# A change to a kernel

A Trainium2 kernel in raw Bass. Each change is traced through the code before it is run; then its result is given, and at the end why.

## The inputs

From the reference program:

~~~python
kernel_name = 'mk_seq_preln_d1_jaxref_r8_f91847'
_drawn_inputs = setup_inputs
def setup_inputs(seed: int=0):
    np.random.seed(seed)
    _w = jnp.asarray
    def _L0_attn_setup():
        import jax, jax.numpy as jnp
        import numpy as np
        H = 8
        LN_EPS = 1e-05
        key = jax.random.key(seed)
        ks = jax.random.split(key, 4)
        B, S, D = (4, 256, 128)
        x = jax.random.normal(ks[0], (B, S, D), dtype=jnp.float32)
        sc = 1.0 / np.sqrt(D)
        Wq = jax.random.normal(ks[1], (D, D), dtype=jnp.float32) * sc
        Wk = jax.random.normal(ks[2], (D, D), dtype=jnp.float32) * sc
        Wv = jax.random.normal(ks[3], (D, D * H), dtype=jnp.float32) * sc
        return {'x': x, 'Wq': Wq, 'bq': jnp.zeros((D,), jnp.float32), 'Wk': Wk, 'bk': jnp.zeros((D,), jnp.float32), 'Wv': Wv, 'bv': jnp.zeros((D * H,), jnp.float32), 'gamma': jnp.ones((D,), jnp.float32), 'beta': jnp.zeros((D,), jnp.float32)}
    _L0_attn_in = _L0_attn_setup()
    def _L0_ffn_setup():
        import jax, jax.numpy as jnp
        import numpy as np
        E = 8
        TOP_K = 2
        D = 128
        DFF = 4 * D
        key = jax.random.key(seed)
        ks = jax.random.split(key, 6)
        b, s = (4, 128)
        x = jax.random.normal(ks[0], (b, s, D), dtype=jnp.float32)
        centroids = jax.random.normal(ks[1], (E, D), dtype=jnp.float32)
        W1 = jax.random.normal(ks[2], (E, D, DFF), dtype=jnp.float32) * (1.0 / np.sqrt(D))
        b1 = jax.random.normal(ks[3], (E, DFF), dtype=jnp.float32) * 0.01
        W2 = jax.random.normal(ks[4], (E, DFF, D), dtype=jnp.float32) * (1.0 / np.sqrt(DFF))
        b2 = jax.random.normal(ks[5], (E, D), dtype=jnp.float32) * 0.01
        return {'x': x, 'centroids': centroids, 'W1': W1, 'b1': b1, 'W2': W2, 'b2': b2}
    _L0_ffn_in = _L0_ffn_setup()
    _d = {'L0_attn_x': _L0_attn_in['x'], 'L0_attn_Wq': _L0_attn_in['Wq'], 'L0_attn_bq': _L0_attn_in['bq'], 'L0_attn_Wk': _L0_attn_in['Wk'], 'L0_attn_bk': _L0_attn_in['bk'], 'L0_attn_Wv': _L0_attn_in['Wv'], 'L0_attn_bv': _L0_attn_in['bv'], 'L0_attn_gamma': _L0_attn_in['gamma'], 'L0_attn_beta': _L0_attn_in['beta'], 'L0_ffn_centroids': _L0_ffn_in['centroids'], 'L0_ffn_W1': _L0_ffn_in['W1'], 'L0_ffn_b1': _L0_ffn_in['b1'], 'L0_ffn_W2': _L0_ffn_in['W2'], 'L0_ffn_b2': _L0_ffn_in['b2']}
    _x0 = _d['L0_attn_x']
    _d['L0_attn_x'] = jax.random.normal(jax.random.fold_in(jax.random.key(seed), 1), (32, 256, 128), dtype=_x0.dtype)
    del _x0
    return _d
def setup_inputs(seed=0):
    import zlib
    import numpy as np
    out = dict(_drawn_inputs(seed))
    spreads = {'L0_attn_bq': (0.0, 0.1),
     'L0_attn_bk': (0.0, 0.8),
     'L0_attn_bv': (0.0, 0.1),
     'L0_attn_gamma': (1.0, 0.2),
     'L0_attn_beta': (0.0, 0.1)}
    factors = {'L0_ffn_b1': 8.0, 'L0_ffn_b2': 8.0}
    for name, (base, spread) in spreads.items():
        noise = np.random.default_rng([zlib.crc32(name.encode()), seed]).standard_normal(out[name].shape)
        drawn = base * np.exp(spread * noise) if base else spread * noise
        out[name] = jnp.asarray(drawn.astype(out[name].dtype))
    for name, factor in factors.items():
        out[name] = (out[name] * factor).astype(out[name].dtype)
    return out
~~~

## The kernel

This version passes the check below. Parts that the changes do not touch are left out, as marked.

~~~python
from contextlib import ExitStack
import concourse.bass as bass
from concourse import mybir
ALU = mybir.AluOpType
ACT = mybir.ActivationFunctionType
AX = mybir.AxisListType
F32 = mybir.dt.float32
F32R = mybir.dt.float32r
BF16 = mybir.dt.bfloat16
I32 = mybir.dt.int32
P = 128
B, S, D = 32, 256, 128
H = 8
DK = D // H
EPS = 1e-5
TILES = B * S // P
PAIR = 2
RING = 4
M_ROW = 96
E = 8
DFF = 4 * D
FC = DFF // P
TOP_K = 2
SLOTS = 512
ROWS = B * S
REGION = ROWS + SLOTS
FFN_TILES = (ROWS * TOP_K + E * (SLOTS - 1)) // SLOTS
WIDTH = D + 2
def build(nc, x_in, Wq, bq, Wk, bk, Wv, bv, gamma, beta, cent, W1, b1, W2, b2, out):
    with ExitStack() as ctx:
        def sb(name, shape, dt=F32):
            return ctx.enter_context(nc.sbuf_tensor(name, shape, dt))
        def sem(name):
            return ctx.enter_context(nc.semaphore(name))
# ... lines 35 to 70 left out
        var2 = sb("var2", [P, 4])
        rstd2 = sb("rstd2", [P, 4])
        y_row = [[sb(f"y_row{n}_{k}", [P, 4, WIDTH]) for k in range(TOP_K)] for n in range(2)]
        yT = sb("yT", [P, 512])
        cent_raw = sb("cent_raw", [E, D])
        centT = sb("centT", [P, E])
        expn = sb("expn", [P, 4, E])
        den = sb("den", [P, 4, E])
        sig = sb("sig", [P, 4, E])
        sig2 = sb("sig2", [P, 4, E])
        eq = sb("eq", [P, 4, E])
        key = sb("key", [P, 4, E])
        chosen = [sb(f"chosen{k}", [P, 4, E]) for k in range(TOP_K)]
        gate = [sb(f"gate{k}", [P, 4]) for k in range(TOP_K)]
        best = [sb(f"best{k}", [P, 4]) for k in range(TOP_K)]
        gate_sum = sb("gate_sum", [P, 4])
        gate_rcp = sb("gate_rcp", [P, 4])
        picked = sb("picked", [P, 5, E], BF16)
        before = sb("before", [P, P], BF16)
        ones_bf = sb("ones_bf", [P, P], BF16)
        fill = sb("fill", [P, E])
        slot_all = sb("slot_all", [P, 4, E])
        slot_sel = [sb(f"slot_sel{k}", [P, 4, E]) for k in range(TOP_K)]
        slot_f = sb("slot_f", [P, TOP_K, 4])
        slot_idx = [sb(f"slot_idx{n}", [P, TOP_K, 4], I32) for n in range(2)]
        e_desc_i = sb("e_desc_i", [P, E], I32)
        e_desc = sb("e_desc", [P, E])
        region_i = sb("region_i", [P, E], I32)
        region = sb("region", [P, E])
        token_i = sb("token_i", [P, 4], I32)
        token = sb("token", [P, 4])
        total = sb("total", [P, E])
        tiles_i = sb("tiles_i", [P, 2, E], I32)
        tiles_f = sb("tiles_f", [P, E])
        tiles_end = sb("tiles_end", [P, E])
        ones_e = sb("ones_e", [P, E])
        tile_i = sb("tile_i", [P, FFN_TILES], I32)
        tile_n = sb("tile_n", [P, FFN_TILES])
        passed = sb("passed", [P, FFN_TILES, E])
        passed_end = sb("passed_end", [P, FFN_TILES, E])
        tile_e = sb("tile_e", [P, FFN_TILES])
        tile_start = sb("tile_start", [P, FFN_TILES])
        tile_k = sb("tile_k", [P, FFN_TILES])
        tile_row = sb("tile_row", [P, FFN_TILES])
        table = sb("table", [P, FFN_TILES, 2], I32)
        pad_start = sb("pad_start", [P, E], I32)
        pad_rows = sb("pad_rows", [P, SLOTS // P, WIDTH])
        slots = nc.dram_tensor("slots", (E * REGION + SLOTS, WIDTH), F32).ap()
        b_all = sb("b_all", [P, E, FC + 1])
        b_cur = [sb(f"b_cur{n}", [P, FC + 1]) for n in range(4)]
        y_tile = [sb(f"y_tile{n}", [P, SLOTS // P, WIDTH]) for n in range(4)]
        ps_max = [ctx.enter_context(nc.psum_tensor(f"ps_max{n}", [P, 2, S], F32)) for n in range(2)]
        ps_st = [ctx.enter_context(nc.psum_tensor(f"ps_st{n}", [P, 2, 2, S], F32)) for n in range(2)]
        ps_av = ctx.enter_context(nc.psum_tensor("ps_av", [P, 2, S], F32))
        ps_misc = ctx.enter_context(nc.psum_tensor("ps_misc", [P, 512], F32))
        w_loaded = sem("w_loaded")
        w_ready = sem("w_ready")
        const_ready = sem("const_ready")
        zeros_ready = sem("zeros_ready")
        kzeros_ready = sem("kzeros_ready")
        ones_ready = sem("ones_ready")
        x_loaded = [sem(f"x_loaded{n}") for n in range(2)]
        bn_ready = sem("bn_ready")
        mv_ready = sem("mv_ready")
        var_ready = sem("var_ready")
        rstd_ready = sem("rstd_ready")
        z_ready = sem("z_ready")
        zT_ready = sem("zT_ready")
        xnT_ready = sem("xnT_ready")
        q_proj, k_proj, v_proj = sem("q_proj"), sem("k_proj"), sem("v_proj")
        q_hi_ready, q_lo_ready = sem("q_hi_ready"), sem("q_lo_ready")
        k_hi_ready, k_lo_ready = sem("k_hi_ready"), sem("k_lo_ready")
        v_ready = sem("v_ready")
        stack_placed = [sem(f"stack_placed{n}") for n in range(RING)]
        m_placed = [sem(f"m_placed{n}") for n in range(RING)]
        smax_ready = sem("smax_ready")
        smax_reduced = sem("smax_reduced")
        maxT_ready = sem("maxT_ready")
        neg_maxT_ready = sem("neg_maxT_ready")
        st_ready = sem("st_ready")
        exp_done = sem("exp_done")
        av_done = sem("av_done")
        att_ready = sem("att_ready")
        rden_ready = sem("rden_ready")
        att_n_ready = sem("att_n_ready")
        x1_ready = sem("x1_ready")
        stored = sem("stored")
        x1_stored = sem("x1_stored")
        b_loaded = sem("b_loaded")
        tabling, table_ready = sem("tabling"), sem("table_ready")
        padded = sem("padded")
        y_loaded = [sem(f"y_loaded{n}") for n in range(4)]
        w1_loaded = [sem(f"w1_loaded{n}") for n in range(2)]
        w2_loaded = [sem(f"w2_loaded{n}") for n in range(2)]
        w1_hi_ready, w1_lo_ready = sem("w1_hi_ready"), sem("w1_lo_ready")
        w2_hi_ready, w2_lo_ready = sem("w2_hi_ready"), sem("w2_lo_ready")
        b_ready = sem("b_ready")
        yT2_psum, y_hi_ready, y_lo_ready = sem("yT2_psum"), sem("y_hi_ready"), sem("y_lo_ready")
        h_psum, h_f32_ready, h_hi_ready, h_lo_ready = sem("h_psum"), sem("h_f32_ready"), sem("h_hi_ready"), sem("h_lo_ready")
        o_psum, oT_ready, o_tok_psum, res_ready = sem("o_psum"), sem("oT_ready"), sem("o_tok_psum"), sem("res_ready")
        added = [sem(f"added{n}") for n in range(2)]
        cent_loaded = sem("cent_loaded")
        centT_psum, centT_ready = sem("centT_psum"), sem("centT_ready")
        iota_ready = sem("iota_ready")
        floats_ready = sem("floats_ready")
        route_const = sem("route_const")
        bn2_ready, mv2_ready = sem("bn2_ready"), sem("mv2_ready")
        var2_ready, rstd2_ready = sem("var2_ready"), sem("rstd2_ready")
        y_ready, y_copied = sem("y_ready"), sem("y_copied")
        yT_psum, yT_ready = sem("yT_psum"), sem("yT_ready")
        logits_ready, expn_ready = sem("logits_ready"), sem("expn_ready")
        gating = sem("gating")
        picked_ready = sem("picked_ready")
        rank_ready = sem("rank_ready")
        filled, slots_known = sem("filled"), sem("slots_known")
        scattered = [[sem(f"scattered{n}_{k}") for k in range(TOP_K)] for n in range(2)]
        N_W = 8 * 16
        GATING = 26
        def wait(eng, s, value):
            if not isinstance(value, int) or value > 0:
                eng.wait_ge(s, value)
        class Period:
            def __init__(self, i, r):
                self.i, self.r, self.fixed = i, r, isinstance(i, int)
                self.odd = r % 2 == 1
            def batch(self, lag):
                o = self.r - lag
                b = self.i * 4 + o
                if self.fixed and not 0 <= b < B:
                    return None
                return b, self.i + o // 4, o % 4
            def pair(self, lead):
                o = self.r + lead
                assert o % 2 == 0
                n = self.i * 2 + o // 2
                if self.fixed and not 0 <= n < B // 2:
                    return None
                return n, (o // 2) % 2
        def same_parity(t, lead):
            return t.i + (t.r + lead) // 4
        def periods(eng, body):
            for j in range(-3, 12):
                body(Period(j // 4, j % 4))
            with eng.Fori(3, 7) as i:
                for r in range(4):
                    body(Period(i, r))
            for j in range(28, 42):
                body(Period(j // 4, j % 4))
        def cols(t, first, count):
            pattern = "p h t s -> p (h t s)" if len(t.shape) == 4 else "p h s -> p (h s)"
            return t[:].rearrange(pattern)[:, first * 512:(first + count) * 512]
        w1_raw = [cols(probs[0], n, 1) for n in range(2)]
# ... lines 223 to 239 left out
            def __init__(self, i, r):
                self.i, self.r, self.fixed = i, r, isinstance(i, int)
            def tile(self, lead):
                o = self.r + lead
                n = self.i * 4 + o
                if self.fixed and not 0 <= n < FFN_TILES:
                    return None
                return n, self.i + o // 4, o % 4
        def steps(eng, body):
            last = (FFN_TILES - 3) // 4
            for t in range(-2, 4):
                body(Step(t // 4, t % 4))
            with eng.Fori(1, last) as i:
                for r in range(4):
                    body(Step(i, r))
            for t in range(4 * last, FFN_TILES + 2):
                body(Step(t // 4, t % 4))
        def since(n, back):
            return not isinstance(n, int) or n >= back
        def loads(i, r, ring):
            return 16 * (i + 1) if ring == 4 else 16 * (i * 2 + r // 2 + 1)
        block = ctx.enter_context(nc.Block())
        @block.sync
        def _(sp):
            xt = x_in.rearrange("b (c p) d -> p (b c) d", p=P)
            out_t = out.rearrange("b (c p) d -> p (b c) d", p=P)
            def load_x(n, par):
                sp.dma_start(X1[:, bass.ds(n * 4, 4), :], xt[:, bass.ds(n * 4, 4), :]).then_inc(x_loaded[par], 16)
            load_x(0, 0)
            sp.dma_start(gamma_c[:], gamma.rearrange("(p o) -> p o", o=1)).then_inc(w_loaded, 16)
# ... lines 270 to 277 left out
            def body(t):
# ... lines 279 to 298 left out
                if nb:
                    b = nb[0]
                    wait(sp, x1_ready, b + 1)
                    sp.dma_start(out_t[:, bass.ds(b * 2, 2), :], X1[:, bass.ds(b * 2, 2), :]).then_inc(x1_stored, 16)
            sp.dma_start(cent_raw[:], cent).then_inc(cent_loaded, 16)
            for f in range(FC):
# ... lines 305 to 317 left out
            for e in range(E):
                start = sp.value_load(pad_start[0:1, e:e + 1], min_val=e * REGION, max_val=e * REGION + ROWS)
                sp.dma_start(slots[bass.ds(start, SLOTS), :].rearrange("(c p) w -> p c w", p=P),
                             pad_rows[:]).then_inc(padded, 16)
            def load(t):
                if t.tile(2):
                    n, i, r = t.tile(2)
                    e = sp.value_load(table[0:1, bass.ds(n, 1), 1:2].rearrange("p a b -> p (a b)"), min_val=0, max_val=E - 1)
                    if since(n, 2):
                        sp.wait_ge(w1_lo_ready, n - 1)
                    sp.dma_start(w1_raw[r % 2], W1[bass.ds(e, 1), :, :].rearrange("e d f -> d (e f)")).then_inc(w1_loaded[r % 2], 16)
                if t.tile(1):
                    n, i, r = t.tile(1)
                    e = sp.value_load(table[0:1, bass.ds(n, 1), 1:2].rearrange("p a b -> p (a b)"), min_val=0, max_val=E - 1)
                    row = sp.value_load(table[0:1, bass.ds(n, 1), 0:1].rearrange("p a b -> p (a b)"), min_val=0, max_val=E * REGION)
                    if since(n, 2):
                        sp.wait_ge(w2_lo_ready, n - 1)
                    sp.dma_start(w2_raw[r % 2].rearrange("p (f d) -> p f d", f=FC),
                                 W2[bass.ds(e, 1), :, :].rearrange("e (f p) d -> p (e f) d", p=P)).then_inc(w2_loaded[r % 2], 16)
                    if not since(n, 1):
                        sp.wait_ge(padded, 16 * (E + 1))
                    if since(n, 4):
                        sp.wait_ge(added[r % 2], 64 * (i * 2 + r // 2 - 1))
                    sp.dma_start(y_tile[r][:], slots[bass.ds(row, SLOTS), :].rearrange("(c p) w -> p c w", p=P)).then_inc(y_loaded[r], 16)
            steps(sp, load)
        @block.gpsimd
        def _(pool):
            pool.memset(minus_half[:], -0.5).then_inc(const_ready, 1)
            pool.memset(ident[:], 0.0).then_inc(const_ready, 1)
            for n in range(RING):
                pool.memset(k_stack[n][:].bitcast(F32), 0.0)
            for n in range(2):
                last = pool.memset(v_aug[n][:], 0.0)
            last.then_inc(kzeros_ready, 1)
            pool.wait_ge(kzeros_ready, 1)
            for n in range(RING):
                last = pool.memset(k_stack[n][M_ROW:M_ROW + 1, :, :].bitcast(F32), 1.0)
            last.then_inc(kzeros_ready, 1)
            pool.wait_ge(kzeros_ready, 2)
            for n in range(2):
                last = pool.memset(v_aug[n][:, :, :, DK:DK + 1], 1.0)
            last.then_inc(ones_ready, 1)
            pool.iota(e_desc_i[:], pattern=[[-1, E]], base=E, channel_multiplier=0).then_inc(iota_ready, 1)
            pool.iota(region_i[:], pattern=[[REGION, E]], base=0, channel_multiplier=0).then_inc(iota_ready, 1)
            pool.iota(token_i[:], pattern=[[P, 4]], base=0, channel_multiplier=1).then_inc(iota_ready, 1)
            pool.iota(tile_i[:], pattern=[[1, FFN_TILES]], base=0, channel_multiplier=0).then_inc(iota_ready, 1)
            pool.memset(ones_bf[:], 1.0).then_inc(route_const, 1)
            pool.memset(ones_e[:], 1.0).then_inc(route_const, 1)
            pool.memset(picked[:], 0.0).then_inc(route_const, 1)
            pool.memset(pad_rows[:], 0.0).then_inc(route_const, 1)
            pool.wait_ge(route_const, 4)
            pool.affine_select(out=before[:], in_=ones_bf[:], compare_op=ALU.is_gt, fill=0.0, base=0,
                               pattern=[[1, P]], channel_multiplier=-1).then_inc(route_const, 1)
            pool.memset(pad_rows[:, :, D + 1].bitcast(I32), 2 * ROWS).then_inc(route_const, 1)
            pool.wait_ge(const_ready, 2)
            pool.affine_select(out=ident[:], in_=ident[:], compare_op=ALU.not_equal, fill=1.0, base=0,
                               pattern=[[-1, P]], channel_multiplier=1).then_inc(const_ready, 1)
            def body(t):
                if t.odd:
                    p = t.pair(3)
                    if p:
                        n = p[0]
                        wait(pool, var_ready, n + 1)
                        wait(pool, z_ready, n)
                        pool.tensor_tensor(rstd[:], var_e[:], minus_half[:], ALU.pow).then_inc(rstd_ready, 1)
                k, pr = (1, t.pair(-11)) if t.odd else (0, t.pair(-10))
                if pr:
                    wait(pool, slots_known, pr[0] + 1)
                nb = t.batch(3)
                if nb:
                    b, bi, slot = nb
                    par = slot % 2
                    wait(pool, rden_ready, b + 1)
                    pool.tensor_tensor(att_n[par][:], att[par][:, :, :, 0:DK],
                                       rden[par][:].unsqueeze(3).to_broadcast([P, 2, 8, DK]),
                                       ALU.mult).then_inc(att_n_ready, 1)
                    wait(pool, att_n_ready, b + 1)
                    xs = X1[:, bass.ds(b * 2, 2), :]
                    pool.tensor_tensor(xs, xs, att_n[par][:].rearrange("p g m d -> p g (m d)"),
                                       ALU.add).then_inc(x1_ready, 1)
                if pr:
                    n, par_s = pr
                    for c in range(4):
                        pool.indirect_dma_start(slots, bass.IndirectOffsetOnAxis(slot_idx[par_s][:, k, c:c + 1], 0),
                                                y_row[par_s][k][:, c, :], None).then_inc(scattered[par_s][k], 16)
                p = t.pair(-5) if t.odd else None
                if p:
                    n = p[0]
                    wait(pool, var2_ready, n + 1)
                    wait(pool, y_ready, n)
                    pool.tensor_tensor(rstd2[:], var2[:], minus_half[:], ALU.pow).then_inc(rstd2_ready, 1)
            periods(pool, body)
            out_rows = out.rearrange("b s d -> (b s) d")
            pool.wait_ge(table_ready, 1)
            last_row = pool.to_reg(ROWS - 1)
            def expert(t):
                if t.tile(1):
                    n, i, r = t.tile(1)
                    e = pool.value_load(table[0:1, bass.ds(n, 1), 1:2].rearrange("p a b -> p (a b)"), min_val=0, max_val=E - 1)
                    if since(n, 4):
                        pool.wait_ge(oT_ready, n - 3)
                    pool.wait_ge(b_loaded, 16 * (FC + 1))
                    pool.tensor_copy(b_cur[r][:], b_all[:, bass.ds(e, 1), :].rearrange("p a b -> p (a b)")).then_inc(b_ready, 1)
                if t.tile(-2):
                    n, i, r = t.tile(-2)
                    par = r % 2
                    pool.wait_ge(res_ready, n + 1)
                    if since(n, 1):
                        o = r - 1
                        pool.wait_ge(added[o % 2], 64 * ((i + o // 4) * 2 + (o % 4) // 2 + 1))
                    pool.wait_ge(x1_stored, 16 * B)
                    for c in range(SLOTS // P):
                        pool.indirect_dma_start(
                            out_rows, bass.IndirectOffsetOnAxis(y_tile[r][:, c, D + 1:D + 2].bitcast(I32), 0),
                            res[par][:, c * P:(c + 1) * P], None, bounds_check=last_row, oob_is_err=False,
                            compute_op=ALU.add).then_inc(added[par], 16)
            steps(pool, expert)
            pool.wait_ge(added[0], 64 * ((FFN_TILES + 1) // 2))
            pool.wait_ge(added[1], 64 * (FFN_TILES // 2))
        @block.scalar
        def _(act):
            act.wait_ge(w_loaded, N_W)
            act.wait_ge(centT_psum, 1)
            act.activation(centT[:], ps_misc[:, 0:E], ACT.Copy).then_inc(centT_ready, 1)
            act.activation(Wq_p[:].rearrange("p (d h) -> p d h", h=H),
                           Wq_raw[:].rearrange("p (h d) -> p d h", h=H), ACT.Copy).then_inc(w_ready, 1)
            act.activation(Wk_p[:].rearrange("p (d h) -> p d h", h=H),
                           Wk_raw[:].rearrange("p (h d) -> p d h", h=H), ACT.Copy).then_inc(w_ready, 1)
            def exps(t, hp):
                nb = t.batch(2)
                if nb:
                    b, bi, slot = nb
                    if hp == 0:
                        wait(act, av_done, 2 * b - 2)
                    wait(act, st_ready, 4 * b + hp + 1)
                    act.activation(probs[slot % 2][:, 2 * hp:2 * hp + 2, :, :], ps_st[hp % 2][:], ACT.Exp,
                                   scale=DK ** -0.5).then_inc(exp_done, 1)
            def body(t):
                nb = t.batch(1)
                if nb:
                    b, bi, slot = nb
                    par = slot % 2
                    wait(act, maxT_ready, b + 1)
                    if not (t.fixed and b < 2):
                        o = slot - 2
                        act.wait_ge(m_placed[o % 4], 16 * (bi + o // 4 + 1))
                    act.activation(neg_maxT[par][:], ps_misc[0:H, 0:S], ACT.Copy, scale=-1.0).then_inc(neg_maxT_ready, 1)
                exps(t, 0)
                if nb:
                    wait(act, neg_maxT_ready, b + 1)
                    act.wait_ge(stack_placed[slot], 96 * (bi + 1))
                    act.dma_start(q_stack[slot][M_ROW:M_ROW + 1, :, :].rearrange("p h s -> p (h s)").bitcast(F32),
                                  neg_maxT[par][:].bitcast(F32)).then_inc(m_placed[slot], 16)
                p = None if t.odd else t.pair(2)
                if p:
                    n, par = p
                    wait(act, zT_ready, n + 1)
                    wait(act, v_proj, n - 1)
                    act.activation(xnT[par][:], ps_misc[:], ACT.Identity, bias=beta_c[:, 0:1],
                                   scale=gamma_c[:, 0:1]).then_inc(xnT_ready, 1)
                exps(t, 1)
                pr = t.pair(-7) if t.odd else None
                if pr:
                    ny, py = pr
# ... lines 482 to 486 left out
                    act.activation(y_row[py][1][:, :, 0:D], y_row[py][0][:, :, 0:D], ACT.Copy).then_inc(y_copied, 1)
                if p:
                    wait(act, q_proj, n + 1)
                    if not (t.fixed and n < 2):
                        for o in (t.r + 2 - 4, t.r + 2 - 3):
                            act.wait_ge(stack_placed[o % 4], 96 * (t.i + o // 4 + 1))
                    act.activation(q_hi[par][:], ps_misc[:], ACT.Identity, bias=bq_c[:, 0:1]).then_inc(q_hi_ready, 1)
                exps(t, 2)
                exps(t, 3)
                if p:
                    wait(act, k_proj, n + 1)
                    act.activation(k_hi[par][:], ps_misc[:], ACT.Identity, bias=bk_c[:, 0:1]).then_inc(k_hi_ready, 1)
                if pr:
                    wait(act, logits_ready, ny + 1)
                    wait(act, gating, GATING * ny)
                    act.activation(expn[:], ps_misc[:, 0:4 * E].rearrange("p (c e) -> p c e", e=E), ACT.Exp,
                                   scale=-1.0).then_inc(expn_ready, 1)
            periods(act, body)
            act.wait_ge(table_ready, 1)
            def hidden(t, f):
                if t.tile(0):
                    n, i, r = t.tile(0)
                    par = r % 2
                    if f == 0:
                        act.wait_ge(b_ready, n + 1)
                    act.wait_ge(h_psum, 4 * n + f + 1)
                    if not (t.fixed and 4 * n + f < 2):
                        act.wait_ge(h_lo_ready, 4 * n + f - 1)
                    act.activation(h_f32[f % 2], ps_h[f], ACT.Gelu, bias=b_cur[r][:, f:f + 1]).then_inc(h_f32_ready, 1)
                    if f == 0 and since(n, 2):
                        act.wait_ge(o_psum, n - 1)
                    act.activation(h_hi[par][f], ps_h[f], ACT.Gelu, bias=b_cur[r][:, f:f + 1]).then_inc(h_hi_ready, 1)
            def body_b(t):
                hidden(t, 0)
                hidden(t, 1)
                hidden(t, 2)
                if t.tile(1):
                    n, i, r = t.tile(1)
                    act.wait_ge(yT2_psum, n + 1)
                    act.activation(y_hi[r % 2], ps_y, ACT.Copy).then_inc(y_hi_ready, 1)
                hidden(t, 3)
            steps(act, body_b)
        @block.tensor
        def _(pe):
            pe.wait_ge(const_ready, 3)
            pe.wait_ge(cent_loaded, 16)
            pe.transpose(ps_misc[:, 0:E], cent_raw[:], ident[0:E, 0:E]).then_inc(centT_psum, 1)
            pe.wait_ge(centT_ready, 1)
            pe.wait_ge(ones_ready, 1)
            pe.wait_ge(w_ready, 4)
            pe.wait_ge(route_const, 6)
            def max_unit(t, k):
                nb = t.batch(0)
                if nb:
                    b, bi, slot = nb
                    if k == 0:
                        pe.wait_ge(stack_placed[slot], 96 * (bi + 1))
                    sc, hp = k // 4, k % 4
                    wait(pe, smax_reduced, 8 * b + k - 1)
                    for hh in range(2):
                        h = 2 * hp + hh
                        last = pe.matmul(ps_max[k % 2][:, hh, :], q_stack[slot][0:M_ROW, h, sc * P:(sc + 1) * P],
                                         k_stack[slot][0:M_ROW, h, :], start=True, stop=True)
                    last.then_inc(smax_ready, 1)
            def st_unit(t, h):
                nb = t.batch(2)
                if nb:
                    b, bi, slot = nb
                    if h == 0:
                        pe.wait_ge(m_placed[slot], 16 * (bi + 1))
                    hp = h // 2
                    if h % 2 == 0:
                        wait(pe, exp_done, 4 * b + hp - 1)
                    for tc in range(2):
                        last = pe.matmul(ps_st[hp % 2][:, h % 2, tc, :], k_stack[slot][:, h, tc * P:(tc + 1) * P],
                                         q_stack[slot][:, h, :], start=True, stop=True)
                    if h % 2 == 1:
                        last.then_inc(st_ready, 1)
            def av(t, lag, g):
                nb = t.batch(lag)
                if nb:
                    b, bi, slot = nb
                    n = bi * 2 + slot // 2
                    if g == 0:
                        wait(pe, v_ready, n + 1)
                        wait(pe, att_ready, b)
                    wait(pe, exp_done, 4 * b + 2 * g + 2)
                    for tc in range(2):
                        for j in range(4):
                            h = 4 * g + j
                            last = pe.matmul(ps_av[32 * j:32 * j + 32, g, :],
                                             v_aug[(slot // 2) % 2][:, 2 * (slot % 2) + tc, h, :],
                                             probs[slot % 2][:, h, tc, :], start=(tc == 0), stop=(tc == 1),
                                             tile_position=(0, 32 * j))
                    last.then_inc(av_done, 1)
            def body(t):
                p = None if t.odd else t.pair(2)
                pv = t.pair(-1) if t.odd else None
                for k in range(8):
                    max_unit(t, k)
                    if k == 0 and t.batch(1):
# ... lines 588 to 661 left out
            def three(o, w_hi, w_lo, x_hi, x_lo, start, stop):
                pe.matmul(o, w_hi, x_hi, start=start, stop=False)
                pe.matmul(o, w_lo, x_hi, start=False, stop=False)
                return pe.matmul(o, w_hi, x_lo, start=False, stop=stop)
            def body_b(t):
                for f in range(FC):
                    part = slice(f * P, (f + 1) * P)
                    if t.tile(0):
                        n, i, r = t.tile(0)
                        par = r % 2
                        if f == 0:
                            pe.wait_ge(w1_hi_ready, n + 1)
                            pe.wait_ge(w1_lo_ready, n + 1)
                            pe.wait_ge(y_lo_ready, n + 1)
                        if since(n, 1):
                            pe.wait_ge(h_hi_ready, 4 * (n - 1) + f + 1)
                        three(ps_h[f], w1_hi[par][:, part], w1_lo[par][:, part], y_hi[par], y_lo[par],
                              True, True).then_inc(h_psum, 1)
                    if t.tile(-1):
                        n, i, r = t.tile(-1)
                        par = r % 2
                        if f == 0:
                            pe.wait_ge(w2_hi_ready, n + 1)
                            pe.wait_ge(w2_lo_ready, n + 1)
                            if since(n, 2):
                                pe.wait_ge(oT_ready, n - 1)
                        pe.wait_ge(h_lo_ready, 4 * n + f + 1)
# ... lines 689 to 692 left out
                    if f == 1 and t.tile(-2):
                        n, i, r = t.tile(-2)
                        pe.wait_ge(oT_ready, n + 1)
                        if since(n, 1):
                            pe.wait_ge(res_ready, n)
                        for c in range(SLOTS // P):
                            last = pe.transpose(ps_t[:, c * P:(c + 1) * P], oT[r % 2][:, c * P:(c + 1) * P], ident[:])
                        last.then_inc(o_tok_psum, 1)
                    if f == 1 and t.tile(1):
                        n, i, r = t.tile(1)
                        pe.wait_ge(y_loaded[r], loads(i, r, 4))
                        if since(n, 1):
                            pe.wait_ge(y_lo_ready, n)
                        for c in range(SLOTS // P):
                            last = pe.transpose(ps_y[:, c * P:(c + 1) * P], y_tile[r][:, c, 0:D], ident[:])
                        last.then_inc(yT2_psum, 1)
            steps(pe, body_b)
        @block.vector
        def _(dve):
# ... lines 712 to 718 left out
            dve.wait_ge(w_loaded, N_W)
            dve.tensor_reduce(Wv_s[:], Wv_raw[:].rearrange("p (n g) -> p n g", g=8), AX.X, ALU.add).then_inc(w_ready, 1)
            dve.tensor_reduce(bv_s[:], bv_raw[:].rearrange("p (n g) -> p n g", g=8), AX.X, ALU.add).then_inc(w_ready, 1)
            def reduce_unit(t, k):
                nb = t.batch(0)
                if nb:
                    b, bi, slot = nb
                    if k == 0:
                        wait(dve, maxT_ready, b - 1)
                    sc, hp = k // 4, k % 4
                    wait(dve, smax_ready, 8 * b + k + 1)
                    dve.tensor_reduce(row_max[slot % 2][:, sc, 2 * hp:2 * hp + 2], ps_max[k % 2][:], AX.X,
                                      ALU.max).then_inc(smax_reduced, 1)
            def split(n, par, src_ready, hi, lo, lo_ready, hi_ready, bias):
                wait(dve, hi_ready, n + 1)
                dve.scalar_tensor_tensor(out=lo[par][:], in0=ps_misc[:], scalar=bias[:, 0:1], in1=hi[par][:].bitcast(F32),
                                         op0=ALU.add, op1=ALU.subtract).then_inc(lo_ready, 1)
            def own(n, count):
                wait(dve, gating, GATING * n + count)
            def step(ins):
                ins.then_inc(gating, 1)
            def over_e(a):
                return a[:].unsqueeze(2).to_broadcast([P, 4, E])
            def tile_of(n, c):
                return X1[:, bass.ds(n * 4 + c, 1), :].rearrange("p o d -> p (o d)")
            def normalise_tokens(n):
                wait(dve, x1_ready, 2 * n + 2)
                for c in range(4):
                    dve.bn_stats(bn2[:, c, :], tile_of(n, c)).then_inc(bn2_ready, 1)
            def aggregate_tokens(n):
                for c in range(4):
                    last = dve.bn_aggr(mv2[:, c, :], bn2[:, c, :])
                last.then_inc(mv2_ready, 1)
                wait(dve, mv2_ready, n + 1)
                dve.tensor_scalar(var2[:], mv2[:, :, 1], EPS, None, ALU.add).then_inc(var2_ready, 1)
            def choose(n, par):
                desc = e_desc[:].unsqueeze(1).to_broadcast([P, 4, E])
                wait(dve, expn_ready, n + 1)
                step(dve.tensor_scalar(den[:], expn[:], 1.0, None, ALU.add))
                own(n, 1)
                step(dve.reciprocal(sig[:], den[:]))
                own(n, 2)
                for k, values in enumerate((sig, sig2)):
# ... lines 762 to 772 left out
                    step(dve.scalar_tensor_tensor(out=sig2[:], in0=chosen[k][:], scalar=-2.0, in1=values[:],
                                                  op0=ALU.mult, op1=ALU.add))
                    own(n, base + 6)
                step(dve.tensor_tensor(gate_sum[:], gate[0][:], gate[1][:], ALU.add))
                wait(dve, rank_ready, n)
                dve.tensor_tensor(picked[:, 0:4, :], chosen[0][:], chosen[1][:], ALU.add).then_inc(picked_ready, 1)
                own(n, 15)
                step(dve.reciprocal(gate_rcp[:], gate_sum[:]))
                own(n, 16)
                wait(dve, y_copied, n + 1)
                for k in range(TOP_K):
                    step(dve.tensor_tensor(y_row[par][k][:, :, D], gate[k][:], gate_rcp[:], ALU.mult))
                    step(dve.tensor_copy(y_row[par][k][:, :, D + 1].bitcast(I32), token[:]))
                own(n, 20)
                step(dve.tensor_scalar(token[:], token[:], float(4 * P), None, ALU.add))
            def place(n, par, t):
                rank = ps_misc[:, 0:5 * E].rearrange("p (c e) -> p c e", e=E)
                wait(dve, rank_ready, n + 1)
                own(n, 21)
                step(dve.tensor_tensor(slot_all[:], rank[:, 0:4, :], fill[:].unsqueeze(1).to_broadcast([P, 4, E]), ALU.add))
                own(n, 22)
                dve.tensor_tensor(fill[:], rank[:, 4, :], fill[:], ALU.add).then_inc(filled, 1)
                for k in range(TOP_K):
                    step(dve.tensor_tensor(slot_sel[k][:], slot_all[:], chosen[k][:], ALU.mult))
                own(n, 24)
                wait(dve, filled, n + 1)
                for k in range(TOP_K):
                    step(dve.tensor_reduce(slot_f[:, k, :], slot_sel[k][:], AX.X, ALU.add))
                own(n, 26)
                if not (t.fixed and n < 2):
# ... lines 803 to 805 left out
            def body(t):
                for k in range(8):
# ... lines 808 to 829 left out
                    if k == 0 and not t.odd and t.pair(2):
# ... lines 831 to 833 left out
                        for c in range(4):
                            last = dve.tensor_scalar(z[:, c, :], X1[:, bass.ds(n * 4 + c, 1), :].rearrange("p o d -> p (o d)"),
                                                     mv[:, c, 0:1], rstd[:, c:c + 1], ALU.subtract, ALU.mult)
                        last.then_inc(z_ready, 1)
                    if k == 1 and t.odd and t.pair(3):
# ... lines 839 to 841 left out
                        for c in range(4):
                            dve.bn_stats(bn[:, c, :], X1[:, bass.ds(n * 4 + c, 1), :].rearrange("p o d -> p (o d)")).then_inc(bn_ready, 1)
                    if k == 2 and t.odd and t.pair(3):
                        n, par = t.pair(3)
# ... lines 846 to 848 left out
                        wait(dve, mv_ready, n + 1)
                        dve.tensor_scalar(var_e[:], mv[:, :, 1], 1.0 + EPS, EPS * EPS, ALU.mult, ALU.add).then_inc(var_ready, 1)
                    if k == 3 and t.batch(3):
                        b, bi, slot = t.batch(3)
# ... lines 853 to 866 left out
                    if k == 4 and t.odd and t.pair(-1):
# ... lines 868 to 870 left out
                        dve.tensor_tensor(v_aug[par][:, :, :, 0:DK],
                                          ps_misc[:].rearrange("p (c h d) -> p c h d", c=4, h=H),
                                          bv_s[:].rearrange("p (o h d) -> p o h d", o=1, h=H).to_broadcast([P, 4, H, DK]),
                                          ALU.add).then_inc(v_ready, 1)
            periods(dve, body)
            made = [0]
            def make(ins):
                made[0] += 1
                ins.then_inc(tabling, 1)
                dve.wait_ge(tabling, made[0])
            def over_tiles(a):
                return a[:].unsqueeze(1).to_broadcast([P, FFN_TILES, E])
            dve.wait_ge(filled, B // 2)
            make(dve.tensor_tensor(total[:], fill[:], region[:], ALU.subtract))
            make(dve.tensor_scalar(tiles_i[:, 0, :], total[:], float(SLOTS - 1), None, ALU.add))
            make(dve.tensor_scalar(tiles_i[:, 1, :], tiles_i[:, 0, :], SLOTS.bit_length() - 1, None, ALU.arith_shift_right))
            make(dve.tensor_copy(tiles_f[:], tiles_i[:, 1, :]))
            make(dve.tensor_tensor_scan(tiles_end[:], ones_e[:], tiles_f[:], 0.0, ALU.mult, ALU.add))
            make(dve.tensor_tensor(passed[:], over_tiles(tiles_end),
                                   tile_n[:].unsqueeze(2).to_broadcast([P, FFN_TILES, E]), ALU.is_le))
            make(dve.tensor_reduce(tile_e[:], passed[:], AX.X, ALU.add))
            make(dve.tensor_tensor(passed_end[:], passed[:], over_tiles(tiles_end), ALU.mult))
            make(dve.tensor_reduce(tile_start[:], passed_end[:], AX.X, ALU.max))
            make(dve.tensor_tensor(tile_k[:], tile_n[:], tile_start[:], ALU.subtract))
            make(dve.tensor_scalar(tile_start[:], tile_e[:], float(REGION), None, ALU.mult))
            make(dve.scalar_tensor_tensor(out=tile_row[:], in0=tile_k[:], scalar=float(SLOTS), in1=tile_start[:],
                                          op0=ALU.mult, op1=ALU.add))
            make(dve.tensor_scalar(table[:, :, 0], tile_row[:], float(E * REGION), None, ALU.min))
            make(dve.tensor_scalar(table[:, :, 1], tile_e[:], float(E - 1), None, ALU.min))
            dve.tensor_copy(pad_start[:], fill[:]).then_inc(table_ready, 1)
            dve.wait_ge(table_ready, 1)
            def lo_part(lo, x, hi, s):
                dve.tensor_tensor(lo, x, hi.bitcast(F32), ALU.subtract).then_inc(s, 1)
            def hi_part(hi, x, loaded, value, s):
                dve.wait_ge(loaded, value)
                dve.tensor_copy(hi, x).then_inc(s, 1)
            def body_b(t):
                if t.tile(-2):
                    n, i, r = t.tile(-2)
                    dve.wait_ge(o_psum, n + 1)
                    if since(n, 2):
                        dve.wait_ge(o_tok_psum, n - 1)
                    dve.tensor_scalar(oT[r % 2], ps_o[r % 2], b_cur[r][:, FC:FC + 1], None, ALU.add).then_inc(oT_ready, 1)
                for f in range(FC):
                    if t.tile(0):
                        n, i, r = t.tile(0)
                        dve.wait_ge(h_hi_ready, 4 * n + f + 1)
                        lo_part(h_lo[r % 2][f], h_f32[f % 2], h_hi[r % 2][f], h_lo_ready)
                    if f == 0 and t.tile(0):
                        n, i, r = t.tile(0)
                        hi_part(w2_hi[r % 2], w2_raw[r % 2], w2_loaded[r % 2], loads(i, r, 2), w2_hi_ready)
                    if f == 1 and t.tile(0):
                        n, i, r = t.tile(0)
                        dve.wait_ge(w2_hi_ready, n + 1)
                        lo_part(w2_lo[r % 2], w2_raw[r % 2], w2_hi[r % 2], w2_lo_ready)
                    if f == 1 and t.tile(1):
                        n, i, r = t.tile(1)
                        hi_part(w1_hi[r % 2], w1_raw[r % 2], w1_loaded[r % 2], loads(i, r, 2), w1_hi_ready)
                    if f == 1 and t.tile(-2):
                        n, i, r = t.tile(-2)
                        dve.wait_ge(o_tok_psum, n + 1)
                        if since(n, 2):
                            dve.wait_ge(added[r % 2], 64 * (i * 2 + r // 2))
                        dve.tensor_tensor(res[r % 2].rearrange("p (c d) -> p c d", d=D),
                                          ps_t.rearrange("p (c d) -> p c d", d=D),
                                          y_tile[r][:, :, D:D + 1].to_broadcast([P, SLOTS // P, D]),
                                          ALU.mult).then_inc(res_ready, 1)
                    if f == 2 and t.tile(1):
                        n, i, r = t.tile(1)
                        dve.wait_ge(w1_hi_ready, n + 1)
                        lo_part(w1_lo[r % 2], w1_raw[r % 2], w1_hi[r % 2], w1_lo_ready)
                    if f == 2 and t.tile(1):
                        n, i, r = t.tile(1)
# ... lines 944 to 946 left out
_INS = ['L0_attn_x', 'L0_attn_Wq', 'L0_attn_bq', 'L0_attn_Wk', 'L0_attn_bk', 'L0_attn_Wv', 'L0_attn_bv', 'L0_attn_gamma', 'L0_attn_beta',
        'L0_ffn_centroids', 'L0_ffn_W1', 'L0_ffn_b1', 'L0_ffn_W2', 'L0_ffn_b2']
def kernel(**inputs):
# ... lines 950 to 955 left out
    for name in _INS:
        a = _np.ascontiguousarray(inputs[name])
        arrays[f"in_{name}_dram"] = a
        args.append(nc.dram_tensor(f"in_{name}_dram", a.shape, _mybir.dt.from_np(a.dtype), kind="ExternalInput").ap())
    args.append(nc.dram_tensor("out_0_dram", (B, S, D), F32, kind="ExternalOutput").ap())
# ... lines 961 to 964 left out
~~~

## The check

Each version is built for the chip and then run in the instruction-level simulator with its race detector on. The run must end, and the outputs must be finite and agree with the reference within bounds. A version can fail by a data race, a semaphore race, a deadlock, NaN or inf, wrong values, a read of memory that it has not written, or a refusal by the build. The simulator fills memory that was never written with NaN and refuses most reads of bytes that still belong to an earlier tile.

## Change 1, to the kernel above

~~~diff
--- before.py
+++ after.py
@@ -118,6 +118,8 @@
         slots = nc.dram_tensor("slots", (E * REGION + SLOTS, WIDTH), F32).ap()
         b_all = sb("b_all", [P, E, FC + 1])
         b_cur = [sb(f"b_cur{n}", [P, FC + 1]) for n in range(4)]
+        out_row = [sb(f"out_row{n}", [P, SLOTS // P], I32) for n in range(2)]
+        no_rows = sb("no_rows", [P, SLOTS // P], I32)
         y_tile = [sb(f"y_tile{n}", [P, SLOTS // P, WIDTH]) for n in range(4)]
         ps_max = [ctx.enter_context(nc.psum_tensor(f"ps_max{n}", [P, 2, S], F32)) for n in range(2)]
         ps_st = [ctx.enter_context(nc.psum_tensor(f"ps_st{n}", [P, 2, 2, S], F32)) for n in range(2)]
@@ -169,6 +171,7 @@
         h_psum, h_f32_ready, h_hi_ready, h_lo_ready = sem("h_psum"), sem("h_f32_ready"), sem("h_hi_ready"), sem("h_lo_ready")
         o_psum, oT_ready, o_tok_psum, res_ready = sem("o_psum"), sem("oT_ready"), sem("o_tok_psum"), sem("res_ready")
         added = [sem(f"added{n}") for n in range(2)]
+        out_row_ready = sem("out_row_ready")
         cent_loaded = sem("cent_loaded")
         centT_psum, centT_ready = sem("centT_psum"), sem("centT_ready")
         iota_ready = sem("iota_ready")
@@ -365,7 +368,8 @@
             pool.memset(ones_e[:], 1.0).then_inc(route_const, 1)
             pool.memset(picked[:], 0.0).then_inc(route_const, 1)
             pool.memset(pad_rows[:], 0.0).then_inc(route_const, 1)
-            pool.wait_ge(route_const, 4)
+            pool.memset(no_rows[:], 0).then_inc(route_const, 1)
+            pool.wait_ge(route_const, 5)
             pool.affine_select(out=before[:], in_=ones_bf[:], compare_op=ALU.is_gt, fill=0.0, base=0,
                                pattern=[[1, P]], channel_multiplier=-1).then_inc(route_const, 1)
             pool.memset(pad_rows[:, :, D + 1].bitcast(I32), 2 * ROWS).then_inc(route_const, 1)
@@ -409,6 +413,7 @@
             periods(pool, body)
             out_rows = out.rearrange("b s d -> (b s) d")
             pool.wait_ge(table_ready, 1)
+            pool.wait_ge(x1_stored, 16 * B)
             last_row = pool.to_reg(ROWS - 1)
             def expert(t):
                 if t.tile(1):
@@ -425,10 +430,12 @@
                     if since(n, 1):
                         o = r - 1
                         pool.wait_ge(added[o % 2], 64 * ((i + o // 4) * 2 + (o % 4) // 2 + 1))
-                    pool.wait_ge(x1_stored, 16 * B)
+                    pool.tensor_tensor(out_row[par][:], y_tile[r][:, :, D + 1].bitcast(I32), no_rows[:],
+                                       ALU.add).then_inc(out_row_ready, 1)
+                    pool.wait_ge(out_row_ready, 1)
                     for c in range(SLOTS // P):
                         pool.indirect_dma_start(
-                            out_rows, bass.IndirectOffsetOnAxis(y_tile[r][:, c, D + 1:D + 2].bitcast(I32), 0),
+                            out_rows, bass.IndirectOffsetOnAxis(out_row[par][:, c:c + 1], 0),
                             res[par][:, c * P:(c + 1) * P], None, bounds_check=last_row, oob_is_err=False,
                             compute_op=ALU.add).then_inc(added[par], 16)
             steps(pool, expert)
@@ -534,7 +541,7 @@
             pe.wait_ge(centT_ready, 1)
             pe.wait_ge(ones_ready, 1)
             pe.wait_ge(w_ready, 4)
-            pe.wait_ge(route_const, 6)
+            pe.wait_ge(route_const, 7)
             def max_unit(t, k):
                 nb = t.batch(0)
                 if nb:
~~~

### Trace

1. Hunks in order.
   - Allocations: `out_row[0..1]` and `no_rows`, each `[P, 4]` I32, 16 bytes per partition, 48 in all.
   - Semaphore `out_row_ready`.
   - Pool setup: a fifth counted memset, of `no_rows`, before the wait on `route_const`, now 5 instead of 4.
   - Pool before `steps`: `wait_ge(x1_stored, 16 * B)` appears after the `table_ready` wait.
   - Pool in `expert`: that wait leaves the tile(-2) branch. A `tensor_tensor` copies column D+1 of `y_tile[r]` plus `no_rows` into `out_row[par]` and increments `out_row_ready`. `pool.wait_ge(out_row_ready, 1)` follows, and the indirect DMA takes offsets from `out_row[par][:, c:c + 1]`.
   - TensorE: `route_const` wait 6 becomes 7.

2. `route_const` counts. Before the wait come ones_bf, ones_e, picked, pad_rows and no_rows, which is 5. Then the affine_select makes 6 and the `pad_rows` bitcast memset makes 7. The Pool wait of 5 requires all five memsets, so the affine_select reads a finished `ones_bf` and the second memset overwrites a finished zero fill. The TensorE wait of 7 requires all of them. Vector lines 712 to 718 are left out, and nothing is concluded about a wait there. The printed counts agree.

3. Is `no_rows` written before its first read? Its memset is among the five that Pool waits for at setup, long before `expert`. Value 0 in I32, shape `[P, 4]`, all columns. Yes.

4. Can the moved `x1_stored` wait hang? SP stores batch b after `x1_ready` reaches b + 1, and Pool makes those increments inside `periods(pool, body)`, which is complete in program order before the new wait. 32 stores times 16 is 512, equal to 16 * B. Printed SP code places them ahead of its expert loads and makes them depend on nothing in the Pool expert loop. The wait is met once and stays met, and every later accumulate into `out` remains behind it. Pool's first `b_cur` copy merely comes later. No cycle appears.

5. Operands of the new add. `y_tile[r][:, :, D + 1].bitcast(I32)` has shape `[P, 4]` with a step of WIDTH = 130 four-byte elements; `no_rows` and the output are `[P, 4]` too. All are SBUF, so Pool may access them. The Trainium skill's GPSIMD page states that an add with both inputs and output of one 32-bit integer dtype is exact. Row numbers go up to 2 * ROWS = 16384 for padding, so the bounds check against ROWS - 1 = 8191 still discards those. The values themselves are right.

6. Trip numbers. FFN_TILES = (16384 + 4088) // 512 = 39; `last` = 36 // 4 = 9. Steps run -2 to 3, then 4 to 35 in the loop, then 36 to 40. Pool's tile(-2) gives n = 0 at step 2, n = 1 at step 3, n = 2 at step 4, and n = 38 at step 40. Each trip increments `out_row_ready` once, reaching 39.

7. Is `y_tile[r]` loaded when the add reads it? Pool waits `res_ready >= n + 1`. Vector makes that increment after `o_tok_psum >= n + 1`, and TensorE earlier waited `y_loaded[r]` for tile n before its transposes. The old index reads stood behind the same chain. That side closes.

8. Is `out_row[par]` free when it is rewritten? For n = 2, par = 0, the previous user is n = 0. Pool already waited on n = 1 for `added[0]` at 64 * ((0 + 0) * 2 + 0 + 1) = 64, all four DMAs of tile 0. For n = 3, par = 1, the trip n = 2 waited `added[1]` at 64, covering tile 1. For a middle n = 20 the trip n = 19 waited for tile 18. The write after read is closed.

9. Is the add finished when the DMA reads its indices? The deciding lines are `.then_inc(out_row_ready, 1)` and `pool.wait_ge(out_row_ready, 1)`, with a constant 1.
   - n = 0: the semaphore is 0 before the add, so the wait requires this add. Ordered.
   - n = 1: the semaphore already stands at 1 from tile 0. The wait passes at once, while the add into `out_row[1]` may still be running. The required value would correspond to 2.
   - n = 20 and n = 38: at least 1 already; again nothing of the current add is awaited.

10. Could another wait order the pair? Between the add and the first `indirect_dma_start` stands only that stale wait. The `res_ready` and `added` waits come before the add, and no later wait separates the four DMAs. The add has no other completion semaphore.

11. Could Pool's program order suffice? The Trainium skill's GPSIMD page says consecutive Pool instructions are no barrier between the Q7 cores: one core may begin the next instruction while another still writes its share. Its DMA page says descriptors on this path are generated by a pair of Q7 cores. The 128 indices in a column lie on all eight cores' partitions, so descriptor generation reads bytes written by other cores. This is exactly a dependency that needs the producer's semaphore. The kernel's `att_n_ready >= b + 1` between its two Pool operations uses a rising value for the same kind of pair.

12. Would it be a semaphore race instead? Only Pool's adds increment `out_row_ready`, in a single sequence, and the first trip's increment satisfies value 1. The value is never cleared. The wait is weak rather than ambiguous, so the fault lies in the memory pair: write of `out_row[1]`, read of `out_row[1]` by the DMA offset at n = 1.

13. A secondary consequence: SP reloads `y_tile[r]` after `added[r % 2]`. For tile 4 it needs 64, tile 0's DMAs, and tile 0's add was awaited. For tile 5 it needs `added[1]` = 64, tile 1's DMAs, which are not ordered after tile 1's add. The add's read of `y_tile[1]` therefore also lacks an explicit order against the reload, though in time it is far apart.

14. Weighing. Counts, values, lifetimes of the new buffers and the moved store wait hold. The constant threshold orders only tile 0; from tile 1 onward the index write and the DMA's index read have nothing between them. Stale indices could give wrong sums, but the unordered access comes first and is present on every schedule. The forecast is a data race on `out_row[1]`; the remaining doubt is whether the detector takes Pool's queue order as enough for this pair.

Verdict before the run: it fails with a data race (chance of passing: 9 in 100).

### Result

The version failed with a data race.

~~~text
RaceCondition: Single-core race (core 0)
READ(out_row1) without proper synchronization with prior op WRITE(out_row1) which is Pool instruction #266, but this READ is only synchronized with Pool instructions through #260.
Prior Instruction I-1724 :  PL TensorTensor wait:S[added0]>=64 out=[dt.int32@out_row1_set:[[4, 128], [1, 4]]] in=[dt.int32@y_tile1_set+129:[[520, 128], [130, 4]], dt.int32@no_rows_set:[[4, 128], [1, 4]]] op=AluOpType.add  update:S[out_row_ready]++1
Current Instruction I-1726 :  PL DMACopy wait:S[out_row_ready]>=1 out=[dt.float32@out_0_dram_set:[[128, 8192], [1, 128]]] in=[dt.float32@probs1_set+2560:[[4096, 128], [1, 128]], dt.int32@out_row1_set:[[4, 128], [1, 1]], R[Pool_val_8191_1627]] queue=qPoolDynamic mode=Copy oob_is_err=False cce_op=AluOpType.add single_packet=False ant_dge_precooked=False  update:S[added1]+=16
~~~

## Trying a fix

Step 9 found this fault: its n = 1 case is the message's pair, where I-1724 writes `out_row1` as Pool instruction #266 and I-1726 reads it after `S[out_row_ready]>=1`, ordered only through #260. The repair must make the threshold count every tile's add: `n + 1`.

~~~diff
--- before.py
+++ after.py
@@ -433,5 +433,5 @@
                     pool.tensor_tensor(out_row[par][:], y_tile[r][:, :, D + 1].bitcast(I32), no_rows[:],
                                        ALU.add).then_inc(out_row_ready, 1)
-                    pool.wait_ge(out_row_ready, 1)
+                    pool.wait_ge(out_row_ready, n + 1)
                     for c in range(SLOTS // P):
                         pool.indirect_dma_start(
~~~

Each trip increments `out_row_ready` once, so `n + 1` awaits exactly the add of tile n: 2 at n = 1, 39 at n = 38. It is the only producer and precedes the wait, so no hang arises. The completed add also lies before the `added` counts that release `y_tile[r]`. The `added` wait on tile n - 1 keeps rewriting of `out_row` safe. The remaining doubt is a later fault that the early stop at tile 1 hid. Chance of passing: 94 in 100.

The patched version passed the check.

The run confirms that a threshold of `n + 1` closes the reported race and that no later fault was hidden behind it in the simulator; the patched version was not run on a chip. The patch cures the fault: Pool waits for each tile's own add, and the whole change is kept. It gives up only Pool's running ahead of that add, which the dependency forbids anyway.

## Why change 1 failed

The message reports the unordered pair, and the Trainium skill's GPSIMD page gives the rule: a Pool instruction that reads partitions a different Q7 core wrote just before needs a wait on the producer's semaphore. Before the change the DMAs took their indices straight from `y_tile[r]`, ordered through `res_ready`, `o_tok_psum` and `y_loaded`. Whether a chip would be harmed too was not run.

The trace in hindsight. The forecast was right, and step 9 decided it; steps 10 and 11 add that nothing else orders the pair.

Step 4 rests partly on left-out lines of the SP `body`, which hold its batch lag and other waits. Step 14's open doubt, whether the detector takes Pool's queue order as enough, is settled: it does not.

Step 13 named a second unordered pair, tile 1's add reading `y_tile[1]` against the reload for tile 5. The message does not mention it. The patched version orders that pair as well: the DMAs of tile 1 now come after its add, so SP's wait for `added[1]` at 64 covers the add's read.

To carry over. When a loop waits on a counter that is never cleared or lowered for a result made in the same trip, check that the awaited count rises with the trip, unless another wait orders the pair. A constant 1 on a semaphore that is never cleared or lowered orders only the first trip.
